# A change to a kernel

A Trainium2 kernel in raw Bass. Each change is traced through the code before it is run; then its result is given, and at the end why.

## The inputs

From the reference program:

~~~python
kernel_name = 'mk_gps_d1_gnn_r8_e74e28'
~~~

The reference program's inputs, by name, type and shape:

~~~text
x: float32 [6250, 256]
src: int32 [106250]
dst: int32 [106250]
edge_attr_16: float32 [106250, 16]
L0_gnn_W1: float32 [256, 256]
L0_gnn_b1: float32 [256]
L0_gnn_W2: float32 [256, 256]
L0_gnn_b2: float32 [256]
L0_gnn_eps: float32 [1]
L0_mix_wq: float32 [256, 256]
L0_mix_bq: float32 [256]
L0_mix_wk: float32 [256, 256]
L0_mix_bk: float32 [256]
L0_mix_wv: float32 [256, 256]
L0_mix_bv: float32 [256]
L0_mix_wo: float32 [256, 256]
L0_mix_bo: float32 [256]
L0_ffn_router_w: float32 [8, 256]
L0_ffn_w1: float32 [8, 256, 256]
L0_ffn_b1: float32 [8, 256]
L0_ffn_w2: float32 [8, 256, 256]
L0_ffn_b2: float32 [8, 256]
~~~

## The kernel

This version passes the check below. Parts that the changes do not touch are left out, as marked.

~~~python
from contextlib import ExitStack
import concourse.bass as bass
from concourse import mybir
F32 = mybir.dt.float32
F32R = mybir.dt.float32r
F16 = mybir.dt.float16
I32 = mybir.dt.int32
U32 = mybir.dt.uint32
ALU = mybir.AluOpType
ACT = mybir.ActivationFunctionType
AX_X = mybir.AxisListType.X
P = 128
D = 256
KH = D // P
N = 6250
NE = 8
HD = 32
TILES = -(-N // P)
LAST_ROWS = N - (TILES - 1) * P
SUPER = 2
STEPS = -(-TILES // SUPER)
E = 106250
J = 18
CUTS = 3
JC = J // CUTS
SEG = J * P
MAX_EXTRA = -(-E // SEG) - 1
CHUNKS = -(-E // (P * 32)) * 32
EDGES = CHUNKS * P + (MAX_EXTRA + 1) * SEG
NO_NODE = TILES * P
TABLE_SCALE = 2048.0
LN_EPS = 1e-5
NORM_EPS = 1e-6
LB = 8
LBATCHES = (TILES - 1) // LB
LN_GROUPS = [(0, 8), (8, 16), (16, 32), (32, TILES)]
LN_MOST = max(b - a for a, b in LN_GROUPS)
MAGIC = 0x5F3759DF
G_CHAIN = 32
CTL_CHUNKS = 7
CTL_CHAIN = CTL_CHUNKS + 12
PASSES = ((0, 0), (0, 1), (1, 0))
class Count:
    def __init__(self, sem, per):
        self.sem, self.per = sem, per
    def wait(self, eng, step, k):
        value = step * self.per + k
        if isinstance(value, int) and value <= 0:
            return
        eng.wait_ge(self.sem, value)
class Chain:
    def __init__(self, sem, per):
        self.sem, self.per, self.step, self.k = sem, per, 0, 0
    def begin(self, step):
        self.step, self.k = step, 0
    def inc(self, ins):
        ins.then_inc(self.sem, 1)
        self.k += 1
    def wait(self, eng):
        eng.wait_ge(self.sem, self.step * self.per + self.k)
def rows_of(tile):
    return LAST_ROWS if isinstance(tile, int) and tile == TILES - 1 else P
def tiles_of(step):
    return TILES - SUPER * step if isinstance(step, int) and step == STEPS - 1 else SUPER
def gps_layer(nc, x_d, src_d, dst_d, w, out_d):
    with ExitStack() as ctx:
        def sb(name, shape, dt=F32):
            return ctx.enter_context(nc.sbuf_tensor(name, shape, dt))
        def sem(name):
            return ctx.enter_context(nc.semaphore(name))
        xn_d = nc.dram_tensor("xn_scratch", [N, D], F32).ap()
        table_d = nc.dram_tensor("table_scratch", [N, 2 * D], F16).ap()
        ctl_d = nc.dram_tensor("control_scratch", [TILES, 2], I32).ap()
        rest_d = nc.dram_tensor("rest_scratch", [TILES * P, D], F32).ap()
        with nc.sbuf_tensor("lx", [P, TILES, D], F32) as lx:
# ... lines 76 to 112 left out
        def two(n, k=512):
            return area[:, n:n + k]
        def view(n):
            return two(n).rearrange("p (t c) -> p t c", t=2)
# ... lines 117 to 127 left out
        d_cur = ring32[:, 0:CHUNKS].bitcast(I32)
        d_next = ring32[:, CHUNKS:2 * CHUNKS].bitcast(I32)
        d_bad = ring32[:, 2 * CHUNKS:3 * CHUNKS]
        d_last = ring32[0:TILES, 3 * CHUNKS:4 * CHUNKS].bitcast(I32)
        d_row = ring32[0:TILES, 4 * CHUNKS:4 * CHUNKS + 2 * P].bitcast(I32).rearrange("p (n c) -> p n c", n=2)
        seg_ends = ring32[0:TILES, 4 * CHUNKS + 2 * P:4 * CHUNKS + 2 * P + MAX_EXTRA]
        ltab0 = 4 * CHUNKS + 2 * P + 64
        ltab = ring32[:, ltab0:ltab0 + 2 * LB * D].bitcast(F16).rearrange("p (b t h c) -> p b t h c", b=2, t=LB, h=2)
        lstat = sb("lstat", [P, TILES, 6])
        lmv = sb("lmv", [P, LN_MOST, 2])
        lv = sb("lv", [P, LN_MOST])
        lt = sb("lt", [P, LN_MOST])
        lrs = sb("lrs", [P, TILES])
        lnm = sb("lnm", [P, TILES])
        cs = sb("cs", [P, 16])
        ctl_i = sb("ctl_i", [P, 2], I32)
        row_i = sb("row_i", [P, 2], I32)
        ksm = sb("ksm", [P, KH, P // HD])
        ksum = sb("ksum", [P, KH])
# ... lines 147 to 177 left out
        bank = [ctx.enter_context(nc.psum_tensor(f"bank{i}", [P, 512], F32)) for i in range(8)]
# ... lines 179 to 181 left out
        s_bias, s_wload, s_wo = sem("bias_loaded"), [sem("weights_loaded0"), sem("weights_loaded1")], sem("wo_loaded")
        s_whi, s_wlo, s_wlo2 = sem("weight_hi"), sem("weight_lo"), sem("weight_lo_late")
        s_const, s_bprep = sem("constants"), sem("biases_prepared")
        s_dst, s_ctlchain, s_viol = sem("dst_loaded"), sem("control_chain"), sem("violations_summed")
        s_ctlo, s_ctl, s_most = sem("control_stored"), sem("control_loaded"), sem("control_complete")
# ... lines 187 to 189 left out
        s_xst = [sem(f"xn_stored{b}") for b in range(LBATCHES + 1)]
        s_lchain, s_lxn, s_lhi, s_llo = sem("ln_chain"), sem("ln_xn"), sem("ln_table_hi"), sem("ln_table_lo")
        s_lrs = sem("ln_scales")
        s_lout = [sem("ln_stored0"), sem("ln_stored1")]
        s_mt, s_mhi, s_mlo = sem("mix_transposed"), sem("mix_hi"), sem("mix_lo")
# ... lines 195 to 209 left out
        def count(name, per):
            return Count(sem(name), per)
# ... lines 212 to 233 left out
        def rows(s):
            return P if tiles_of(s) == SUPER else LAST_ROWS
        def super_rows(dram, s):
            if tiles_of(s) == 1:
                return dram[s * SUPER * P:N, :]
            return dram[bass.ds(s * (SUPER * P), SUPER * P), :].rearrange("(t p) c -> p t c", p=P)
        def super_buf(buf, s):
            return buf[0:LAST_ROWS, 0, :] if tiles_of(s) == 1 else buf
        def cut(buf, s):
            return buf[0:rows(s), 0:tiles_of(s)]
        def tokens(buf, s):
            return buf[:, :, 0:(SUPER * P if tiles_of(s) == SUPER else LAST_ROWS)]
        def halves(b):
            return b[:, :].rearrange("p (t c) -> p t c", t=2)
        ORDER = ["trans", "split", "l1 0", "gelu 0", "hot 0 0", "combT", "combcopy", "q", "loadxn", "qexp", "l1 1",
# ... lines 249 to 254 left out
        STAGE = {"a": ("loadxa", "hot", "agg", "h"), "p": ("loadxn",),
# ... lines 256 to 258 left out
        STAGE = {key: stage for stage, keys in STAGE.items() for key in keys}
        AHEAD = {"a": 1, "p": 1, "g": 0, "m": -1}
        LOOP_FROM = 2
        BESIDE_STEPS = 2
        TURNS = (STEPS - 1 - AHEAD["a"] - LOOP_FROM) // 2
        def main_program(eng, stage_fn):
            def step(n, u):
                for name in ORDER:
                    key, *arg = name.split()
                    ahead = AHEAD[STAGE[key]]
                    s = n + ahead
                    if isinstance(n, int) and not (BESIDE_STEPS if STAGE[key] == "a" else 0) <= s < STEPS:
                        continue
                    stage_fn(key, s, [int(n) for n in arg], (u + ahead) % 2)
# ... lines 273 to 276 left out
                    step(turn * 2 + (LOOP_FROM + b), b)
            for n in range(LOOP_FROM + 2 * TURNS, STEPS + 1):
                step(n, n % 2)
        weights = [([w["wk"], w["wv"]], "kv"), ([w["wq"], w["wg1"]], "q1"), ([w["wg2"]], "g2")]
        weights += [([w["we1"][e], w["we2"][e]], e) for e in (NE - 1, *range(NE - 1))]
        PIECES = [0]
        for sources, _ in weights:
            PIECES.append(PIECES[-1] + len(sources))
        EARLY_W = 3
        BESIDE = {1: ["w 3 0"], 3: ["w 3 1"]}
        for n in range(EARLY_W + 1, len(weights)):
            freed = LB * (n - EARLY_W)
            for i in range(2):
                BESIDE.setdefault(min(freed + 2 * i, TILES - 1), []).append(f"w {n} {i}")
        for j, names in {6: ["loadxa 0", "hot 0 0"], 13: ["agg 0 0"], 14: ["hot 0 1"], 23: ["agg 0 1", "loadxa 1"],
                         24: ["hot 1 0"], 33: ["agg 1 0"], 34: ["hot 1 1"], 43: ["agg 1 1"]}.items():
            BESIDE[j] = BESIDE.get(j, []) + names
        def mix_program(eng, tile_fn, weight_fn, stage_fn):
            def hook(j):
                for name in BESIDE.get(j, []):
                    key, *arg = name.split()
                    n = int(arg[0])
                    if key == "w":
                        weight_fn(n, int(arg[1]))
                    elif key == "loadxa":
                        stage_fn(key, n, [], n % 2)
                    else:
                        for part in range(CUTS):
                            stage_fn(key, n, [int(arg[1]), part], n % 2)
                        if key == "agg":
                            stage_fn("h", n, [int(arg[1])], n % 2)
            for j in range(TILES):
                tile_fn(j, j % 2)
                hook(j)
        def pair_program(eng, tile_fn, start=0):
            for u in range(start, 2):
                tile_fn(u, 0, u)
            with eng.Fori(1, TILES // 2) as r:
                for u in range(2):
                    tile_fn(r * 2 + u, r, u)
            for tile in range(TILES // 2 * 2, TILES):
                tile_fn(tile, tile // 2, tile % 2)
        def ln_tiles(b):
            return min(LB * (b + 1), TILES)
        def ln_batch(dram, b):
            if b == LBATCHES:
                return dram[b * LB * P:N, :]
            return dram[b * LB * P:(b + 1) * LB * P, :].rearrange("(t p) c -> p t c", p=P)
        def ln_x(b):
            return lx[0:LAST_ROWS, LB * b, :] if b == LBATCHES else lx[:, LB * b:LB * (b + 1), :]
        def beyond(j, k=TILES):
            return isinstance(j, int) and j >= k
        def wait_tile(eng, s, value):
            if not (isinstance(value, int) and value <= 0):
                eng.wait_ge(s, value)
        def parts(n, part):
            key = weights[n][1]
            if key == "kv":
                dst = [wkv[:, part, :, 0:D], wkv[:, part, :, D:2 * D]]
            elif key == "q1":
                dst = [wq[:, part], wg1[:, part]]
            elif key == "g2":
                dst = [wg2[:, part]]
            else:
                dst = [we1[:, part, key], we2[:, part, key]]
            return [(d, stage_w[:, n % 2, i * KH:(i + 1) * KH, :]) for i, d in enumerate(dst)]
        def staged(n):
            return [(source.rearrange("(k p) n -> p k n", p=P), stage_w[:, n % 2, i * KH:(i + 1) * KH, :])
                    for i, source in enumerate(weights[n][0])]
        def loaded_pieces(n):
            return sum(PIECES[i + 1] - PIECES[i] for i in range(n % 2, n + 1, 2))
        block = ctx.enter_context(nc.Block())
        @block.sync
        def _(sp):
            def load_w(n):
                if n >= 2:
                    sp.wait_ge(s_wlo, PIECES[n - 1])
                for source, to in staged(n):
                    sp.dma_start(to, source).then_inc(s_wload[n % 2], 16)
            for half in range(2):
                cut_ = slice(half * LB // 2, (half + 1) * LB // 2)
                sp.dma_start(lx[:, cut_, :], ln_batch(x_d, 0)[:, cut_]).then_inc(s_lx[half], 16)
            sp.dma_start(ln_x(1), ln_batch(x_d, 1)).then_inc(s_lx[2], 16)
            sp.dma_start(d_cur, dst_d[0:P * CHUNKS].rearrange("(p c) -> p c", p=P)).then_inc(s_dst, 16)
            sp.dma_start(d_next, dst_d[1:P * CHUNKS + 1].rearrange("(p c) -> p c", p=P)).then_inc(s_dst, 16)
            sp.dma_start(d_last, w["last_dst"].broadcast_to([TILES, CHUNKS])).then_inc(s_dst, 16)
            for b in range(2, LBATCHES):
                sp.dma_start(ln_x(b), ln_batch(x_d, b)).then_inc(s_lx[b + 1], 16)
            sp.wait_ge(s_lzero, 1)
            sp.dma_start(ln_x(LBATCHES), ln_batch(x_d, LBATCHES)).then_inc(s_lx[LBATCHES + 1], 16)
            load_w(0)
            for b in range(LBATCHES + 1):
                last = b == LBATCHES
                sp.wait_ge(s_llo, ln_tiles(b))
                rows16 = ltab[0:LAST_ROWS, b % 2, 0].rearrange("p h c -> p (h c)") if last else \
                    ltab[:, b % 2].rearrange("p t h c -> p t (h c)")
                sp.dma_start(ln_batch(table_d, b), rows16).then_inc(s_lout[b % 2], 16)
                if b == 1:
                    load_w(1)
                elif b == 2:
                    load_w(2)
                elif b == 3:
                    sp.wait_ge(s_ctlchain, CTL_CHAIN)
                    sp.dma_start(ctl_d, ctl_i[0:TILES, :]).then_inc(s_ctlo, 16)
                    sp.wait_ge(s_ctlo, 16)
                    sp.dma_start(control[:, :, :], ctl_d.rearrange("(o t) c -> o t c", o=1)).then_inc(s_ctl, 16)
            sp.wait_ge(s_most, 1)
            def start_of(tile):
                return sp.value_load(control[0:1, tile, 0:1] if isinstance(tile, int) else control[0:1, bass.ds(tile, 1), 0],
                                     min_val=0, max_val=E)
            def segment(dram, start):
                return dram[bass.ds(start, SEG)].rearrange("(p j) -> p j", p=P)
            extra = sp.value_load(most[0:1, 0:1], min_val=0, max_val=MAX_EXTRA)
            def table_complete():
                for b in range(2):
                    sp.wait_ge(s_lout[b], 16 * len(range(b, LBATCHES + 1, 2)))
                sp.sem_inc(s_table, 1)
            with sp.If(extra > 0):
# ... lines 395 to 399 left out
                with sp.Fori(0, extra) as k:
                    with sp.Fori(0, TILES) as tile:
                        start = start_of(tile)
                        sp.dma_start(idx_stage[:, 0, :], segment(src_d, start + (k * SEG + SEG))).then_inc(s_xidx, 16)
                        sp.dma_start(dst_stage[:, 0, :], segment(dst_d, start + (k * SEG + SEG))).then_inc(s_xdst, 16)
                        sp.dma_start(xa[:, 0, :], rest_d[bass.ds(tile * P, P), :]).then_inc(s_xbase, 16)
                        sp.wait_ge(s_xadd, 1)
# ... lines 407 to 409 left out
                        sp.sem_clear(s_xout)
            def indices(tile, r, u):
                start = start_of(tile)
                if not (isinstance(r, int) and r == 0):
                    sp.wait_ge(s_gath[u], r * (16 * J))
                    sp.sem_inc(s_gate, 1)
                    sp.wait_ge(c_rel.sem, tile - 1)
                    sp.sem_inc(s_gate, 1)
                sp.dma_start(idx_stage[:, u, :], segment(src_d, start)).then_inc(s_idx[u], 16)
                sp.dma_start(dst_stage[:, u, :], segment(dst_d, start)).then_inc(s_dstl[u], 16)
            sp.sem_inc(s_rest, 1)
            for tile in range(2):
                indices(tile, 0, tile)
            with sp.If(extra < 1):
                table_complete()
            sp.wait_ge(s_lxn, TILES)
            for b in range(LBATCHES + 1):
                sp.dma_start(ln_batch(xn_d, b), ln_x(b)).then_inc(s_xst[b], 16)
                if b == 1:
                    load_w(EARLY_W)
            load_w(EARLY_W + 1)
            sp.dma_start(wo[:, :, :], w["wo"].rearrange("(k p) n -> p k n", p=P)).then_inc(s_wo, 16)
            pair_program(sp, indices, 2)
        @block.gpsimd
        def _(pool):
            pool.memset(lx[:, TILES - 1, :], 0.0).then_inc(s_lzero, 1)
            for u in range(2):
                pool.memset(vf[:, u, :, P:P + 2], 1.0).then_inc(s_kv1, 1)
            pool.memset(ident[:, :], 0.0).then_inc(s_const, 1)
            pool.memset(headmask[:, :], 0.0).then_inc(s_const, 1)
            pool.memset(ones[:, :], 1.0).then_inc(s_const, 1)
            pool.iota(tile_base[:, :], [[P, TILES]], base=0, channel_multiplier=0,
# ... lines 442 to 457 left out
            def weight_lo(n):
                pool.wait_ge(s_whi, PIECES[n + 1])
                for (lo, whole), (hi, _) in zip(parts(n, 1), parts(n, 0)):
                    pool.tensor_tensor(out=lo, in0=whole, in1=hi.bitcast(F32), op=ALU.subtract).then_inc(s_wlo, 1)
            def table_lo(tile):
                t, b = tile % LB, tile // LB
                pool.wait_ge(s_lhi, tile + 1)
                pool.tensor_tensor(out=ltab[:, b % 2, t, 1, :], in0=lx[:, tile, :], in1=ltab[:, b % 2, t, 0, :],
                                   op=ALU.subtract).then_inc(s_llo, 1)
            for tile in range(TILES):
                table_lo(tile)
                if tile == 2 * LB - 1:
                    pool.wait_ge(s_ctlchain, CTL_CHUNKS)
                    for n in range(2):
                        pool.indirect_dma_start(
                            out=d_row[:, n, :], out_offset=None, in_=dst_d[0:(CHUNKS + 1) * P].rearrange("(c p) -> c p", p=P),
                            in_offset=bass.IndirectOffsetOnAxis(ap=row_i[0:TILES, n:n + 1].bitcast(U32), axis=0),
                            bounds_check=CHUNKS, oob_is_err=False).then_inc(s_row[n], 16)
                elif tile == 3 * LB - 1:
                    weight_lo(0)
                elif tile == 5 * LB - 1:
                    weight_lo(1)
            weight_lo(2)
            def gather(u, j, landed):
                pool.indirect_dma_start(
                    out=ring[:, u, j, :].bitcast(F32), out_offset=None, in_=table_d.bitcast(F32),
                    in_offset=bass.IndirectOffsetOnAxis(ap=idx_stage[:, u, j:j + 1].bitcast(U32), axis=0)).then_inc(landed, 16)
            pool.wait_ge(s_table, 1)
            pool.wait_ge(s_most, 1)
            extra = pool.value_load(most[0:1, 0:1], min_val=0, max_val=MAX_EXTRA)
            with pool.If(extra > 0):
# ... lines 489 to 494 left out
            def gathers(tile, r, u):
                pool.wait_ge(s_idx[u], r * 16 + 16)
                if not isinstance(r, int):
                    pool.sem_inc(s_grant, 1)
                if not (isinstance(r, int) and r == 0):
                    pool.wait_ge(c_agg.sem, tile - 1)
                    if not isinstance(r, int):
                        pool.sem_inc(s_grant, 1)
                for j in range(J):
                    gather(u, j, s_gath[u])
            pair_program(pool, gathers)
        @block.scalar
        def _(act):
            act.dma_start(bkv[:, 0, :], w["bk"].broadcast_to([P, D])).then_inc(s_bias, 16)
            act.dma_start(bkv[:, 1, :], w["bv"].broadcast_to([P, D])).then_inc(s_bias, 16)
            act.dma_start(bout[:, :], w["bg2"].broadcast_to([P, D])).then_inc(s_bias, 16)
            act.dma_start(bout2[:, :], w["bo"].broadcast_to([P, D])).then_inc(s_bias, 16)
            act.dma_start(bq[:, :], w["bq"]).then_inc(s_bias, 16)
            act.dma_start(bg1[:, :], w["bg1"]).then_inc(s_bias, 16)
            act.dma_start(be1[:, :, :], w["be1"]).then_inc(s_bias, 16)
            act.dma_start(be2[:, :], w["be2"]).then_inc(s_bias, 16)
            act.dma_start(eps1[:, :], w["eps"].broadcast_to([P, 1])).then_inc(s_bias, 16)
            act.dma_start(wr_f[:, :, :], w["wr"]).then_inc(s_bias, 16)
            def weight_hi(n):
                act.wait_ge(s_wload[n % 2], 16 * loaded_pieces(n))
                for hi, whole in parts(n, 0):
                    act.activation(hi, whole, ACT.Copy).then_inc(s_whi, 1)
            def weight_beside(n, i):
                act.wait_ge(s_wload[n % 2], 16 * loaded_pieces(n))
                if n > EARLY_W and i == 0:
                    b = n - EARLY_W - 1
                    act.wait_ge(s_mt, ln_tiles(b))
                    act.wait_ge(s_xst[b], 16)
                hi, whole = parts(n, 0)[i]
                act.activation(hi, whole, ACT.Copy).then_inc(s_whi, 1)
                if EARLY_W < n < len(weights) - 1 and i == 0:
                    act.wait_ge(s_wlo2, PIECES[n] - PIECES[EARLY_W])
                    for source, to in staged(n + 1):
                        act.dma_start(to, source).then_inc(s_wload[(n + 1) % 2], 16)
            def table_hi(tile):
                t, b = tile % LB, tile // LB
                if t == 0 and b >= 2:
                    act.wait_ge(s_lout[b % 2], 16 * (b // 2))
                act.wait_ge(s_lxn, tile + 1)
                act.activation(ltab[:, b % 2, t, 0, :], lx[:, tile, :], ACT.Copy).then_inc(s_lhi, 1)
            for n, (first, stop) in enumerate(LN_GROUPS):
                act.wait_ge(s_lrs, n + 1)
                for tile in range(first, stop):
                    act.activation(lx[:, tile, :], lx[:, tile, :], ACT.Identity,
                                   bias=lnm[:, tile:tile + 1], scale=lrs[:, tile:tile + 1]).then_inc(s_lxn, 1)
                    if tile > first:
                        table_hi(tile - 1)
                    if tile == 3 * LB - 2:
                        weight_hi(0)
                    elif tile == 5 * LB - 2:
                        weight_hi(1)
                table_hi(stop - 1)
            weight_hi(2)
            act.wait_ge(s_bias, 160)
            act.activation(wr[:, 0], wr_f[:, :, :], ACT.Copy).then_inc(s_wrs, 1)
            def split_mix(j, u):
                r = rows_of(j)
                act.wait_ge(s_mt, j + 1)
                wait_tile(act, s_kvp, j - 1)
                act.activation(mxT[:, u, 0, :, 0:r], halves(ps_mt[u])[:, :, 0:r], ACT.Copy,
                               scale=1.0 / TABLE_SCALE).then_inc(s_mhi, 1)
            def mix_tile(j, u):
                if not beyond(j + 2):
                    split_mix(j + 2, u)
                r = rows_of(j)
                act.wait_ge(s_kb, j + 1)
                wait_tile(act, s_kf, j - 1)
                act.activation(kr[0:r, u, :], kb[0:r, u, :], ACT.Relu, scale=-1.0).then_inc(s_kr, 1)
                act.wait_ge(s_kr, j + 1)
                act.activation(kr[0:r, u, :], kr[0:r, u, :], ACT.Exp, scale=-1.0).then_inc(s_ke, 1)
                wait_tile(act, s_kva, j - 1)
                act.activation(vf[0:r, u, :, 0:P], halves(ps_kvp[u])[0:r, 1, :].rearrange("p (k c) -> p k c", k=KH),
                               ACT.Copy).then_inc(s_vf, 1)
            def stage(key, s, arg, v):
                i = arg[0] if arg else None
                if key == "loadxn":
                    c_tx.wait(act, s, 0)
                    act.dma_start(super_buf(xn2, s), super_rows(xn_d, s)).then_inc(c_xn2.sem, 16)
                elif key == "loadxa":
                    if isinstance(s, int) and s == 0:
                        act.wait_ge(s_table, 1)
                        act.wait_ge(s_rest, 1)
                        act.wait_ge(s_xst[0], 16)
                        stage("loadxn", 0, [], 0)
                    c_h.wait(act, s, 0)
# ... lines 585 to 588 left out
                elif key == "gelu":
# ... lines 590 to 595 left out
                    c_l2.wait(act, s, i - 1)
                    act.activation(tokens(gT[:, i % 2, 0], s), tokens(halves(ps_l1[i % 2]), s), ACT.Copy).then_inc(c_ghi.sem, 1)
                elif key == "store" and not (isinstance(s, int) and s == 0):
                    c_add.wait(act, s, 0)
                    act.dma_start(super_rows(out_d, s - 1), super_buf(acc[:, 1 - v], s - 1)).then_inc(c_out.sem, 16)
                elif key == "combcopy":
                    c_ct.wait(act, s, 1)
                    n = SUPER * P if tiles_of(s) == SUPER else LAST_ROWS
                    act.activation(combT[:, 0:n], ps_l2[1][0:NE, 0:n], ACT.Copy).then_inc(c_ctc.sem, 1)
                elif key == "split":
                    c_x1.wait(act, s, 0)
# ... lines 607 to 609 left out
                    act.activation(tokens(xT[:, 0], s), tokens(halves(ps_g[0]), s), ACT.Copy,
                                   scale=1.0 / TABLE_SCALE).then_inc(c_xhi.sem, 1)
                    c_th.wait(act, s, 1)
                    c_w1.wait(act, s, 0)
                    act.activation(tokens(hT[:, 0], s), tokens(halves(ps_g[1]), s), ACT.Copy,
                                   scale=1.0 / TABLE_SCALE).then_inc(c_hhi.sem, 1)
                elif key == "qexp":
                    c_q.wait(act, s, 1)
# ... lines 618 to 624 left out
                elif key == "relu":
# ... lines 626 to 631 left out
                    c_o.wait(act, s, 0)
                    act.activation(tokens(rTs[:, 0], s), tokens(halves(ps_g[0]), s), ACT.Copy).then_inc(c_rhi.sem, 1)
                elif key == "spread":
                    c_nr.wait(act, s, 1)
                    r, nt = rows(s), tiles_of(s)
                    act.activation(ex[0:r, 0:nt].rearrange("p t (h c) -> p (t h) c", c=HD),
                                   rn8[0:r, 0:nt].rearrange("p t k h -> p (t k h)").rearrange("p (h o) -> p h o", o=1).broadcast_to(
                                       [r, nt * D // HD, HD]), ACT.Copy).then_inc(c_nx.sem, 1)
                elif key == "qsplit":
                    c_qs.wait(act, s, 1)
# ... lines 642 to 674 left out
        def _(pe):
# ... lines 676 to 678 left out
            def chunk_sum(u, j):
                return pe.matmul(ps_agg[:, :], onehot[:, u, j, :], ring[:, u, j, :], start=j == 0, stop=j == J - 1)
# ... lines 681 to 691 left out
            def transposes_mix(j, u):
                r = rows_of(j)
                wait_tile(pe, s_mlo, j - 1)
                for k in range(KH):
                    last = pe.transpose(halves(ps_mt[u])[:, k, 0:r], lx[0:r, j, k * P:(k + 1) * P], ident[0:r, 0:r])
                last.then_inc(s_mt, 1)
# ... lines 698 to 710 left out
            def accumulate_mix(j, u):
                r = rows_of(j)
                pe.wait_ge(s_kf, j + 1)
                pe.wait_ge(s_vf, j + 1)
                for k in range(KH):
                    last = pe.matmul(ps_kva[k][:, 0:P + 1], kf[0:r, u, k * P:(k + 1) * P], vf[0:r, u, k, 0:P + 1],
                                     start=isinstance(j, int) and j == 0, stop=isinstance(j, int) and j == TILES - 1,
                                     skip_group_check=True)
                last.then_inc(s_kva, 1)
            def mix_tile(j, u):
                late = isinstance(j, int) and j < 2
                if not beyond(j + 2) and not late:
                    transposes_mix(j + 2, u)
                project_mix(j, u)
                if late:
                    transposes_mix(j + 2, u)
                if not (isinstance(j, int) and j < 2):
                    accumulate_mix(j - 2, u)
            def product_T(bank_, weight, act_parts, s):
                for half in range(KH):
                    n = 0
                    for wp, ap in PASSES:
                        for k in range(KH):
                            last = pe.matmul(tokens(halves(bank_), s)[:, half], weight[:, wp, k, half * P:(half + 1) * P],
                                             tokens(act_parts[:, ap], s)[:, k], start=n == 0,
                                             stop=n == len(PASSES) * KH - 1, skip_group_check=True)
                            n += 1
                return last
            def product(bank_, pairs, s, t):
                r = rows(s)
                n = 0
                for act_parts, weight in pairs:
                    for wp, ap in PASSES:
                        for k in range(KH):
                            last = pe.matmul(halves(bank_)[0:r, t, :], act_parts[:, ap, k, t * P:t * P + r],
                                             weight[:, wp, k, :], start=n == 0,
                                             stop=n == len(pairs) * len(PASSES) * KH - 1, skip_group_check=True)
                            n += 1
                return last
            def transposes(bank_, src, s, ready=None):
                r = rows(s)
                for t in range(tiles_of(s)):
                    if ready:
                        ready.wait(pe, s, t + 1)
                    for k in range(KH):
                        last = pe.transpose(halves(bank_)[:, k, t * P:t * P + r], src[0:r, t, k * P:(k + 1) * P],
                                            ident[0:r, 0:r])
                return last
            def stage(key, s, arg, v):
# ... lines 760 to 847 left out
                elif key == "agg" and i < tiles_of(s):
# ... lines 849 to 853 left out
                    for j in range(part * JC, (part + 1) * JC):
                        last = chunk_sum(i, j)
                    if part == CUTS - 1:
                        last.then_inc(c_agg.sem, 1)
            pe.wait_ge(s_wlo, PIECES[1])
            pe.wait_ge(s_kv1, 2)
            pe.wait_ge(s_lxn, TILES)
            transposes_mix(0, 0)
            transposes_mix(1, 1)
            mix_program(pe, mix_tile, lambda n, i: None, stage)
            for j in range(TILES - 2, TILES):
                accumulate_mix(j, j % 2)
            pe.wait_ge(s_kvx, 3)
            for k in range(KH):
                last = pe.transpose(ps_g[0][:, k * P:(k + 1) * P], kvm[:, k, :], ident[:, :])
            last.then_inc(s_kvy, 1)
            pe.wait_ge(s_kvx, 6)
            pe.wait_ge(s_wo, 16)
            for k in range(KH):
                last = pe.matmul(halves(ps_g[1])[:, k, :], kvmT[:, k, :], wo[:, k, :], start=True, stop=True)
            last.then_inc(s_kvy, 1)
            pe.wait_ge(s_wlo, PIECES[EARLY_W])
            pe.wait_ge(s_wlo2, PIECES[-1] - PIECES[EARLY_W])
            pe.wait_ge(s_wrs, 2)
            pe.wait_ge(s_kvx, 7)
            main_program(pe, stage)
        @block.vector
        def _(dve):
            def rsqrt(v, y, t, inc, wait):
                inc(dve.tensor_scalar(y.bitcast(I32), v.bitcast(I32), 1, None, ALU.logical_shift_right))
                wait()
                inc(dve.tensor_scalar(y.bitcast(I32), y.bitcast(I32), -1.0, float(MAGIC), ALU.mult, ALU.add))
                for _ in range(3):
                    wait()
                    inc(dve.tensor_tensor(t, y, y, ALU.mult))
                    wait()
                    inc(dve.scalar_tensor_tensor(out=t, in0=t, scalar=-0.5, in1=v, op0=ALU.mult, op1=ALU.mult))
                    wait()
                    inc(dve.scalar_tensor_tensor(out=y, in0=t, scalar=1.5, in1=y, op0=ALU.add, op1=ALU.mult))
                wait()
            def small_values():
                dve.wait_ge(s_bias, 160)
                dve.tensor_tensor(bout[:, :], bout[:, :], bout2[:, :], ALU.add).then_inc(s_bprep, 1)
                dve.wait_ge(s_bprep, 1)
                dve.memset(bout2[:, :], 0.0).then_inc(s_bprep, 1)
                dve.tensor_scalar(nbq[:, :], bq[:, :], -1.0, None, ALU.mult).then_inc(s_bprep, 1)
                dve.tensor_scalar(bq1[:, :], bq[:, :], 1.0, None, ALU.add).then_inc(s_bprep, 1)
                dve.tensor_scalar(eps1[:, :], eps1[:, :], 1.0, None, ALU.add).then_inc(s_bprep, 1)
                dve.wait_ge(s_bprep, 5)
                dve.tensor_copy(own_scale[:, :], eps1[:, :]).then_inc(s_bprep, 1)
# ... lines 904 to 916 left out
            chain, stats_left = [0], []
            def l_inc(ins):
                ins.then_inc(s_lchain, 1)
                chain[0] += 1
            def l_wait():
                if stats_left:
                    tile_stats(stats_left.pop(0))
                dve.wait_ge(s_lchain, chain[0])
            T = TILES
            def control_chunks():
                dve.wait_ge(s_dst, 48)
                dve.wait_ge(s_const, 9 + P // HD)
                dve.tensor_tensor(d_bad, d_next, d_cur, ALU.is_lt).then_inc(s_ctlchain, 1)
                dve.wait_ge(s_ctlchain, 1)
                dve.tensor_reduce(cs[:, 4:5], d_bad, AX_X, ALU.add).then_inc(s_ctlchain, 1)
                dve.wait_ge(s_ctlchain, 2)
                for n in range(2):
                    dve.tensor_scalar(d_bad[0:T, :], d_last, cs[0:T, n:n + 1], None, ALU.is_lt).then_inc(s_ctlchain, 1)
                    dve.wait_ge(s_ctlchain, 3 + 2 * n)
                    dve.tensor_reduce(cs[0:T, 5 + n:6 + n], d_bad[0:T, :], AX_X, ALU.add).then_inc(s_ctlchain, 1)
                    dve.wait_ge(s_ctlchain, 4 + 2 * n)
                dve.tensor_copy(row_i[0:T, :], cs[0:T, 5:7]).then_inc(s_ctlchain, 1)
            def control_edges():
                k = CTL_CHUNKS
                for n in range(2):
                    dve.wait_ge(s_row[n], 16)
                    dve.tensor_scalar(d_bad[0:T, 0:P], d_row[:, n, :], cs[0:T, n:n + 1], None, ALU.is_lt).then_inc(s_ctlchain, 1)
                    dve.wait_ge(s_ctlchain, k + 1)
                    dve.tensor_reduce(cs[0:T, 7 + n:8 + n], d_bad[0:T, 0:P], AX_X, ALU.add).then_inc(s_ctlchain, 1)
                    dve.wait_ge(s_ctlchain, k + 2)
                    k += 2
                dve.scalar_tensor_tensor(out=cs[0:T, 9:11], in0=cs[0:T, 5:7], scalar=float(P), in1=cs[0:T, 7:9],
                                         op0=ALU.mult, op1=ALU.add).then_inc(s_ctlchain, 1)
                dve.wait_ge(s_viol, 1)
                dve.tensor_scalar(cs[0:T, 11:12], ps_g[2][0:T, 0:1], 0.5, None, ALU.is_lt).then_inc(s_ctlchain, 1)
                dve.wait_ge(s_ctlchain, k + 2)
                dve.tensor_tensor(cs[0:T, 12:13], cs[0:T, 10:11], cs[0:T, 9:10], ALU.subtract).then_inc(s_ctlchain, 1)
                dve.tensor_tensor(ctl_i[0:T, 0:1], cs[0:T, 9:10], cs[0:T, 11:12], ALU.mult).then_inc(s_ctlchain, 1)
                dve.wait_ge(s_ctlchain, k + 4)
                dve.tensor_scalar(d_bad[0:T, 0:MAX_EXTRA], seg_ends, cs[0:T, 12:13], None, ALU.is_lt).then_inc(s_ctlchain, 1)
                dve.wait_ge(s_ctlchain, k + 5)
                dve.tensor_reduce(cs[0:T, 13:14], d_bad[0:T, 0:MAX_EXTRA], AX_X, ALU.add).then_inc(s_ctlchain, 1)
                dve.wait_ge(s_ctlchain, k + 6)
                dve.scalar_tensor_tensor(out=cs[0:T, 14:15], in0=cs[0:T, 13:14], scalar=float(-MAX_EXTRA), in1=cs[0:T, 11:12],
                                         op0=ALU.add, op1=ALU.mult).then_inc(s_ctlchain, 1)
                dve.wait_ge(s_ctlchain, k + 7)
                dve.tensor_scalar(ctl_i[0:T, 1:2], cs[0:T, 14:15], float(MAX_EXTRA), None, ALU.add).then_inc(s_ctlchain, 1)
                assert k + 8 == CTL_CHAIN
            def control_most():
                dve.wait_ge(s_ctl, 16)
                dve.tensor_reduce(most[0:1, 0:1], control[0:1, :, 1], AX_X, ALU.max).then_inc(s_most, 1)
            def tile_stats(tile):
                if tile % LB == 0 or tile == LB // 2:
                    dve.wait_ge(s_lx[tile // LB + (tile > 0)], 16)
                dve.bn_stats(lstat[:, tile, :], lx[:, tile, :]).then_inc(s_lstat, 1)
            def scales(first, stop):
                nt = stop - first
                dve.wait_ge(s_lstat, stop)
                for t in range(nt):
                    l_inc(dve.bn_aggr(lmv[:, t, :], lstat[:, first + t, :]))
                l_wait()
                l_inc(dve.tensor_scalar(lv[:, 0:nt], lmv[:, 0:nt, 1], LN_EPS, TABLE_SCALE ** -2, ALU.add, ALU.mult))
                l_wait()
                rsqrt(lv[:, 0:nt], lrs[:, first:stop], lt[:, 0:nt], l_inc, l_wait)
                dve.scalar_tensor_tensor(out=lnm[:, first:stop], in0=lmv[:, 0:nt, 0], scalar=-1.0, in1=lrs[:, first:stop],
                                         op0=ALU.mult, op1=ALU.mult).then_inc(s_lrs, 1)
            between = {0: [control_chunks], 1: [control_edges], 3: [control_most, small_values]}
            for tile in range(*LN_GROUPS[0]):
                tile_stats(tile)
            for n, (first, stop) in enumerate(LN_GROUPS):
                if n + 1 < len(LN_GROUPS):
                    stats_left += range(*LN_GROUPS[n + 1])
                scales(first, stop)
                while stats_left:
                    tile_stats(stats_left.pop(0))
                for step in between.get(n, []):
# ... lines 993 to 995 left out
            def relative(u, tile):
                return dve.tensor_scalar(dst_rel[:, u, :], dst_stage[:, u, :],
                                         tile_base[:, tile:tile + 1] if isinstance(tile, int) else tile_base[:, bass.ds(tile, 1)],
                                         None, ALU.subtract)
            def onehots(u, c, n):
                for j in range(c, c + n):
                    last = dve.tensor_scalar(onehot[:, u, j, :], iota_h[:, :], dst_rel[:, u, j:j + 1], None, ALU.is_equal)
                return last
            def sum_part(part, r):
                return ps_agg[0:r, part * D:(part + 1) * D]
            extra = dve.value_load(most[0:1, 0:1], min_val=0, max_val=MAX_EXTRA)
            with dve.If(extra > 0):
                with dve.Fori(0, extra):
                    with dve.Fori(0, TILES) as tile:
                        dve.wait_ge(s_xdst, 16)
                        dve.sem_clear(s_xdst)
                        relative(0, tile).then_inc(s_xchain, 1)
                        dve.wait_ge(s_xchain, 1)
                        onehots(0, 0, J).then_inc(s_xhot, 1)
                        dve.wait_ge(s_xsum, 1)
                        dve.sem_clear(s_xsum)
                        dve.wait_ge(s_xbase, 16)
                        dve.sem_clear(s_xbase)
                        dve.tensor_tensor(xa[:, 0, :], sum_part(0, P), xa[:, 0, :], ALU.add).then_inc(s_xchain, 1)
                        dve.wait_ge(s_xchain, 2)
                        dve.sem_clear(s_xchain)
                        dve.tensor_tensor(xa[:, 0, :], sum_part(1, P), xa[:, 0, :], ALU.add).then_inc(s_xadd, 1)
                dve.memset(own_scale[:, :], 1.0).then_inc(s_bprep, 1)
            def weight_beside(n, i):
                dve.wait_ge(s_whi, PIECES[n] + i + 1)
                lo, whole = parts(n, 1)[i]
                dve.tensor_tensor(lo, whole, parts(n, 0)[i][0].bitcast(F32), ALU.subtract).then_inc(s_wlo2, 1)
            def split_mix(j, u):
                r = rows_of(j)
                dve.wait_ge(s_mhi, j + 1)
                dve.scalar_tensor_tensor(out=mxT[:, u, 1, :, 0:r], in0=halves(ps_mt[u])[:, :, 0:r], scalar=1.0 / TABLE_SCALE,
                                         in1=mxT[:, u, 0, :, 0:r].bitcast(F32), op0=ALU.mult,
                                         op1=ALU.subtract).then_inc(s_mlo, 1)
            def mix_tile(j, u):
                r = rows_of(j)
                dve.wait_ge(s_kvp, j + 1)
                wait_tile(dve, s_kf, j - 1)
                dve.tensor_tensor(kb[0:r, u, :], ps_kvp[u][0:r, 0:D], bkv[0:r, 0, :], ALU.add).then_inc(s_kb, 1)
                if not beyond(j + 2):
                    split_mix(j + 2, u)
                if not (isinstance(j, int) and j == 0):
                    features_mix(j - 1, 1 - u)
            def features_mix(j, u):
                r = rows_of(j)
                dve.wait_ge(s_ke, j + 1)
                wait_tile(dve, s_kva, j - 1)
                dve.scalar_tensor_tensor(out=kf[0:r, u, :], in0=kb[0:r, u, :], scalar=0.0, in1=kr[0:r, u, :],
                                         op0=ALU.max, op1=ALU.add).then_inc(s_kf, 1)
            gchain = Chain(s_gchain, G_CHAIN)
            def gate():
                dve.sem_inc(s_gate, 1)
            def lo_part(parts_, whole, s):
                return dve.tensor_tensor(tokens(parts_[:, 1], s), tokens(whole, s), tokens(parts_[:, 0], s).bitcast(F32), ALU.subtract)
            def stage(key, s, arg, v):
                i = arg[0] if arg else None
                r, nt = rows(s), tiles_of(s)
# ... lines 1057 to 1065 left out
                elif key == "h" and i < nt:
                    c_xa.wait(dve, s, 16)
                    if i == 0:
                        gate()
                        with dve.If(extra > 0):
                            c_rest.wait(dve, s, 16)
                            dve.scalar_tensor_tensor(out=cut(xa, s), in0=cut(xa, s), scalar=eps1[0:r, 0:1], in1=cut(h[v], s),
                                                     op0=ALU.mult, op1=ALU.add).then_inc(c_xr.sem, 1)
                            c_xr.wait(dve, s, 1)
                            gate()
                    c_th.wait(dve, s, -1)
                    c_agg.wait(dve, s, i + 1)
                    dve.scalar_tensor_tensor(out=h[v][0:r, i, :], in0=xa[0:r, i, :], scalar=own_scale[0:r, 0:1],
                                             in1=sum_part(0, r), op0=ALU.mult, op1=ALU.add).then_inc(c_hp.sem, 1)
                    c_hp.wait(dve, s, i + 1)
                    dve.tensor_tensor(h[v][0:r, i, :], sum_part(1, r), h[v][0:r, i, :], ALU.add).then_inc(c_h.sem, 1)
# ... lines 1082 to 1084 left out
                elif key == "add":
                    c_l2.wait(dve, s, i + 1)
                    c_accb.wait(dve, s, 1) if i == 0 else c_add.wait(dve, s, i)
                    for t in range(nt):
                        last = dve.scalar_tensor_tensor(out=acc[0:r, v, t, :], in0=halves(ps_l2[i % 2])[0:r, t, :],
# ... lines 1090 to 1173 left out
                    def over(ap, n):
                        return ap[0:r, 0:nt].rearrange("p (t o) -> p t o", o=1).broadcast_to([r, nt, n])
# ... lines 1176 to 1216 left out
def kernel(x, src, dst, edge_attr_16, L0_gnn_W1, L0_gnn_b1, L0_gnn_W2, L0_gnn_b2, L0_gnn_eps, L0_mix_wq, L0_mix_bq,
# ... lines 1218 to 1222 left out
    def columns(v):
        return np.ascontiguousarray(np.asarray(v).reshape(-1, KH, P).transpose(2, 0, 1))
# ... lines 1225 to 1240 left out
    aps = {k: nc.dram_tensor(f"in_{k}", list(a.shape), mybir.dt.from_np(a.dtype), kind="ExternalInput").ap()
           for k, a in arrays.items()}
    out = nc.dram_tensor("out", [N, D], F32, kind="ExternalOutput").ap()
# ... lines 1244 to 1247 left out
~~~

## The check

Each version is built for the chip and then run in the instruction-level simulator with its race detector on. The run must end, and the outputs must be finite and agree with the reference within bounds. A version can fail by a data race, a semaphore race, a deadlock, NaN or inf, wrong values, a read of memory that it has not written, or a refusal by the build. The simulator fills memory that was never written with NaN and refuses most reads of bytes that still belong to an earlier tile.

## Change 1, to the kernel above

~~~diff
--- before.py
+++ after.py
@@ -134,7 +134,7 @@
         ltab0 = 4 * CHUNKS + 2 * P + 64
         ltab = ring32[:, ltab0:ltab0 + 2 * LB * D].bitcast(F16).rearrange("p (b t h c) -> p b t h c", b=2, t=LB, h=2)
         lstat = sb("lstat", [P, TILES, 6])
-        lmv = sb("lmv", [P, LN_MOST, 2])
+        lmv = sb("lmv", [P, TILES, 2])
         lv = sb("lv", [P, LN_MOST])
         lt = sb("lt", [P, LN_MOST])
         lrs = sb("lrs", [P, TILES])
@@ -283,21 +283,20 @@
         for sources, _ in weights:
             PIECES.append(PIECES[-1] + len(sources))
         EARLY_W = 3
-        BESIDE = {1: ["w 3 0"], 3: ["w 3 1"]}
-        for n in range(EARLY_W + 1, len(weights)):
-            freed = LB * (n - EARLY_W)
+        BESIDE = {6: ["loadxa 0", "hot 0 0"], 13: ["agg 0 0"], 14: ["hot 0 1"], 23: ["agg 0 1", "loadxa 1"],
+                  24: ["hot 1 0"], 33: ["agg 1 0"], 34: ["hot 1 1"], 43: ["agg 1 1"]}
+        for n in range(EARLY_W, len(weights)):
             for i in range(2):
-                BESIDE.setdefault(min(freed + 2 * i, TILES - 1), []).append(f"w {n} {i}")
-        for j, names in {6: ["loadxa 0", "hot 0 0"], 13: ["agg 0 0"], 14: ["hot 0 1"], 23: ["agg 0 1", "loadxa 1"],
-                         24: ["hot 1 0"], 33: ["agg 1 0"], 34: ["hot 1 1"], 43: ["agg 1 1"]}.items():
-            BESIDE[j] = BESIDE.get(j, []) + names
+                at = max(1, LB * (n - EARLY_W)) + 2 * i
+                for key, j in (("hi", at), ("lo", at + 2)) + ((("load", at + 3),) if i == 1 else ()):
+                    BESIDE.setdefault(min(j, TILES - 1), []).append(f"{key} {n} {i}")
         def mix_program(eng, tile_fn, weight_fn, stage_fn):
             def hook(j):
                 for name in BESIDE.get(j, []):
                     key, *arg = name.split()
                     n = int(arg[0])
-                    if key == "w":
-                        weight_fn(n, int(arg[1]))
+                    if key in ("hi", "lo", "load"):
+                        weight_fn(key, n, int(arg[1]))
                     elif key == "loadxa":
                         stage_fn(key, n, [], n % 2)
                     else:
@@ -308,10 +307,10 @@
             for j in range(TILES):
                 tile_fn(j, j % 2)
                 hook(j)
-        def pair_program(eng, tile_fn, start=0):
+        def pair_program(eng, tile_fn, start=0, loop_from=1):
             for u in range(start, 2):
                 tile_fn(u, 0, u)
-            with eng.Fori(1, TILES // 2) as r:
+            with eng.Fori(loop_from, TILES // 2) as r:
                 for u in range(2):
                     tile_fn(r * 2 + u, r, u)
             for tile in range(TILES // 2 * 2, TILES):
@@ -357,13 +356,13 @@
                 cut_ = slice(half * LB // 2, (half + 1) * LB // 2)
                 sp.dma_start(lx[:, cut_, :], ln_batch(x_d, 0)[:, cut_]).then_inc(s_lx[half], 16)
             sp.dma_start(ln_x(1), ln_batch(x_d, 1)).then_inc(s_lx[2], 16)
-            sp.dma_start(d_cur, dst_d[0:P * CHUNKS].rearrange("(p c) -> p c", p=P)).then_inc(s_dst, 16)
-            sp.dma_start(d_next, dst_d[1:P * CHUNKS + 1].rearrange("(p c) -> p c", p=P)).then_inc(s_dst, 16)
-            sp.dma_start(d_last, w["last_dst"].broadcast_to([TILES, CHUNKS])).then_inc(s_dst, 16)
             for b in range(2, LBATCHES):
                 sp.dma_start(ln_x(b), ln_batch(x_d, b)).then_inc(s_lx[b + 1], 16)
             sp.wait_ge(s_lzero, 1)
             sp.dma_start(ln_x(LBATCHES), ln_batch(x_d, LBATCHES)).then_inc(s_lx[LBATCHES + 1], 16)
+            sp.dma_start(d_cur, dst_d[0:P * CHUNKS].rearrange("(p c) -> p c", p=P)).then_inc(s_dst, 16)
+            sp.dma_start(d_next, dst_d[1:P * CHUNKS + 1].rearrange("(p c) -> p c", p=P)).then_inc(s_dst, 16)
+            sp.dma_start(d_last, w["last_dst"].broadcast_to([TILES, CHUNKS])).then_inc(s_dst, 16)
             load_w(0)
             for b in range(LBATCHES + 1):
                 last = b == LBATCHES
@@ -375,7 +374,7 @@
                     load_w(1)
                 elif b == 2:
                     load_w(2)
-                elif b == 3:
+                elif b == 4:
                     sp.wait_ge(s_ctlchain, CTL_CHAIN)
                     sp.dma_start(ctl_d, ctl_i[0:TILES, :]).then_inc(s_ctlo, 16)
                     sp.wait_ge(s_ctlo, 16)
@@ -422,14 +421,16 @@
                 indices(tile, 0, tile)
             with sp.If(extra < 1):
                 table_complete()
+            load_w(EARLY_W)
+            load_w(EARLY_W + 1)
             sp.wait_ge(s_lxn, TILES)
             for b in range(LBATCHES + 1):
+                wait_tile(sp, s_mt, LB * b - LB // 2)
                 sp.dma_start(ln_batch(xn_d, b), ln_x(b)).then_inc(s_xst[b], 16)
-                if b == 1:
-                    load_w(EARLY_W)
-            load_w(EARLY_W + 1)
+                if b in (2, 3):
+                    indices(b, 1, b % 2)
             sp.dma_start(wo[:, :, :], w["wo"].rearrange("(k p) n -> p k n", p=P)).then_inc(s_wo, 16)
-            pair_program(sp, indices, 2)
+            pair_program(sp, indices, 2, 2)
         @block.gpsimd
         def _(pool):
             pool.memset(lx[:, TILES - 1, :], 0.0).then_inc(s_lzero, 1)
@@ -466,14 +467,14 @@
                                    op=ALU.subtract).then_inc(s_llo, 1)
             for tile in range(TILES):
                 table_lo(tile)
-                if tile == 2 * LB - 1:
+                if tile == 3 * LB + 2:
                     pool.wait_ge(s_ctlchain, CTL_CHUNKS)
                     for n in range(2):
                         pool.indirect_dma_start(
                             out=d_row[:, n, :], out_offset=None, in_=dst_d[0:(CHUNKS + 1) * P].rearrange("(c p) -> c p", p=P),
                             in_offset=bass.IndirectOffsetOnAxis(ap=row_i[0:TILES, n:n + 1].bitcast(U32), axis=0),
                             bounds_check=CHUNKS, oob_is_err=False).then_inc(s_row[n], 16)
-                elif tile == 3 * LB - 1:
+                elif tile == 4 * LB - 1:
                     weight_lo(0)
                 elif tile == 5 * LB - 1:
                     weight_lo(1)
@@ -519,18 +520,19 @@
                 act.wait_ge(s_wload[n % 2], 16 * loaded_pieces(n))
                 for hi, whole in parts(n, 0):
                     act.activation(hi, whole, ACT.Copy).then_inc(s_whi, 1)
-            def weight_beside(n, i):
-                act.wait_ge(s_wload[n % 2], 16 * loaded_pieces(n))
-                if n > EARLY_W and i == 0:
-                    b = n - EARLY_W - 1
-                    act.wait_ge(s_mt, ln_tiles(b))
-                    act.wait_ge(s_xst[b], 16)
-                hi, whole = parts(n, 0)[i]
-                act.activation(hi, whole, ACT.Copy).then_inc(s_whi, 1)
-                if EARLY_W < n < len(weights) - 1 and i == 0:
-                    act.wait_ge(s_wlo2, PIECES[n] - PIECES[EARLY_W])
-                    for source, to in staged(n + 1):
-                        act.dma_start(to, source).then_inc(s_wload[(n + 1) % 2], 16)
+            def weight_beside(key, n, i):
+                if key == "hi":
+                    act.wait_ge(s_wload[n % 2], 16 * loaded_pieces(n))
+                    if n > EARLY_W and i == 0:
+                        b = n - EARLY_W - 1
+                        act.wait_ge(s_mt, ln_tiles(b))
+                        act.wait_ge(s_xst[b], 16)
+                    hi, whole = parts(n, 0)[i]
+                    act.activation(hi, whole, ACT.Copy).then_inc(s_whi, 1)
+                elif key == "load" and n + 2 < len(weights):
+                    act.wait_ge(s_wlo2, PIECES[n + 1] - PIECES[EARLY_W])
+                    for source, to in staged(n + 2):
+                        act.dma_start(to, source).then_inc(s_wload[n % 2], 16)
             def table_hi(tile):
                 t, b = tile % LB, tile // LB
                 if t == 0 and b >= 2:
@@ -544,7 +546,7 @@
                                    bias=lnm[:, tile:tile + 1], scale=lrs[:, tile:tile + 1]).then_inc(s_lxn, 1)
                     if tile > first:
                         table_hi(tile - 1)
-                    if tile == 3 * LB - 2:
+                    if tile == 4 * LB - 2:
                         weight_hi(0)
                     elif tile == 5 * LB - 2:
                         weight_hi(1)
@@ -860,7 +862,7 @@
             pe.wait_ge(s_lxn, TILES)
             transposes_mix(0, 0)
             transposes_mix(1, 1)
-            mix_program(pe, mix_tile, lambda n, i: None, stage)
+            mix_program(pe, mix_tile, lambda key, n, i: None, stage)
             for j in range(TILES - 2, TILES):
                 accumulate_mix(j, j % 2)
             pe.wait_ge(s_kvx, 3)
@@ -973,14 +975,14 @@
                 nt = stop - first
                 dve.wait_ge(s_lstat, stop)
                 for t in range(nt):
-                    l_inc(dve.bn_aggr(lmv[:, t, :], lstat[:, first + t, :]))
+                    l_inc(dve.bn_aggr(lmv[:, first + t, :], lstat[:, first + t, :]))
                 l_wait()
-                l_inc(dve.tensor_scalar(lv[:, 0:nt], lmv[:, 0:nt, 1], LN_EPS, TABLE_SCALE ** -2, ALU.add, ALU.mult))
+                l_inc(dve.tensor_scalar(lv[:, 0:nt], lmv[:, first:stop, 1], LN_EPS, TABLE_SCALE ** -2, ALU.add, ALU.mult))
                 l_wait()
                 rsqrt(lv[:, 0:nt], lrs[:, first:stop], lt[:, 0:nt], l_inc, l_wait)
-                dve.scalar_tensor_tensor(out=lnm[:, first:stop], in0=lmv[:, 0:nt, 0], scalar=-1.0, in1=lrs[:, first:stop],
+                dve.scalar_tensor_tensor(out=lnm[:, first:stop], in0=lmv[:, first:stop, 0], scalar=-1.0, in1=lrs[:, first:stop],
                                          op0=ALU.mult, op1=ALU.mult).then_inc(s_lrs, 1)
-            between = {0: [control_chunks], 1: [control_edges], 3: [control_most, small_values]}
+            between = {2: [control_chunks], 3: [small_values, control_edges, control_most]}
             for tile in range(*LN_GROUPS[0]):
                 tile_stats(tile)
             for n, (first, stop) in enumerate(LN_GROUPS):
@@ -1003,6 +1005,7 @@
                 return last
             def sum_part(part, r):
                 return ps_agg[0:r, part * D:(part + 1) * D]
+            dve.wait_ge(s_most, 1)
             extra = dve.value_load(most[0:1, 0:1], min_val=0, max_val=MAX_EXTRA)
             with dve.If(extra > 0):
                 with dve.Fori(0, extra):
@@ -1021,7 +1024,9 @@
                         dve.sem_clear(s_xchain)
                         dve.tensor_tensor(xa[:, 0, :], sum_part(1, P), xa[:, 0, :], ALU.add).then_inc(s_xadd, 1)
                 dve.memset(own_scale[:, :], 1.0).then_inc(s_bprep, 1)
-            def weight_beside(n, i):
+            def weight_beside(key, n, i):
+                if key != "lo":
+                    return
                 dve.wait_ge(s_whi, PIECES[n] + i + 1)
                 lo, whole = parts(n, 1)[i]
                 dve.tensor_tensor(lo, whole, parts(n, 0)[i][0].bitcast(F32), ALU.subtract).then_inc(s_wlo2, 1)
~~~

### Trace

1. Hunks in the diff's order.
- `lmv`: `LN_MOST` (17) slots become `TILES` (49), which is 136 B to 392 B per partition, +256 B.
- `BESIDE`: "w" becomes "hi", "lo" and "load" entries with shifted tile numbers. `mix_program` passes `key`.
- `pair_program` gains `loop_from`.
- SP: the three `s_dst` loads move after all lx loads. The control store and load move from b=3 to b=4.
- SP: `load_w(3)` and `load_w(4)` move ahead of `s_lxn`. xn stores wait on `s_mt`. `indices(2)` and `indices(3)` go between stores; the loop starts at r=2.
- Pool: row gather at tile 26, `weight_lo(0)` at tile 31.
- ACT: `weight_beside` is split by key. `weight_hi(0)` moves to tile 30.
- PE: the lambda takes three arguments.
- DVE: `lmv` is indexed by `first + t`; `between` is reordered; a wait on `s_most` is added; `weight_beside` acts only on "lo".

2. Constants. N=6250 gives TILES=49, LAST_ROWS=106, STEPS=25, LBATCHES=6, CHUNKS=832. There are 11 weight groups and PIECES = 0,2,4,5,7,9,11,13,15,17,19,21. The growth of 256 B is small and the full total cannot be formed from the printed lines.

3. `lmv`. Group 3 writes `lmv[:, 32..48]` and then reads `lmv[:, 32:49, 1]`, seventeen slots into `lv[:, 0:17]`. The `l_wait()` between them covers all the `bn_aggr` increments. The `lnm` operation reads `lmv[:, first:stop, 0]`, the same slots, and groups no longer reuse them. Shapes match, and nothing unwritten is read.

4. Can the moved control work lock up with the table pipeline? `control_chunks` now follows `scales(16, 32)`, which has already raised `s_lrs` to 3. It waits for `s_dst` 48, from loads that SP issues after `s_lzero` and before any wait on `s_llo`. Seven increments reach CTL_CHUNKS.
Pool waits for that after `table_lo(26)`, which needs ACT tiles only up to 26, within group 2. ACT's tile 24 needs `s_lout[1] >= 16`, the store of b=1, which SP issues after 16 `s_llo`. This closes.

5. `weight_lo(0)` at tile 31 against SP's `load_w(2)` at b=2, which waits `s_wlo >= PIECES[1]` = 2. SP has already issued the b=2 store.
Pool must reach tile 31, needing ACT's `table_hi(31)` in batch 3, whose buffer condition is the b=1 store. ACT runs `weight_hi(0)` at tile 30 after `s_wload[0] >= 32`, and `load_w(0)` was issued before the batch loop. So SP goes on.
ACT tile 32 needs `s_lout[0] >= 32`, the b=0 and b=2 stores, both issued. Tile 40 needs b=1 and b=3; b=3 follows once `s_llo` reaches 32. `weight_hi(1)` at tile 38 needs `load_w(1)`, issued at b=1. No cycle.

6. At b=4 SP stores, then waits CTL_CHAIN. ACT's tile 48 needs `s_lout[0] >= 48`, from b=0, 2 and 4, and the b=4 store precedes that wait. DVE runs `small_values`, then `control_edges`, then `control_most`. Lines 904 to 916 are left out; where the second `s_wrs` increment is made is not printed.
If DVE waited there for ACT's post-loop work, would that cycle? ACT's `weight_hi(2)` needs `load_w(2)`, issued at b=2, and `table_hi(48)` needs the b=4 store. Neither needs CTL_CHAIN, so even that placement ends. `s_row` comes from pool tile 26. The left-out PE lines that raise `s_viol` cannot be checked.

7. `most`. `control_most` now directly precedes the `value_load` of the same bytes on DVE, apart from lines 993 to 995. The added `dve.wait_ge(s_most, 1)` orders them. The Trainium skill's VectorE page warns that same-engine read-after-write needs a semaphore, and here it has one.

8. Aliasing in `ring32`: d_cur through d_row end below `ltab0` = 3648, and ltab ends at 7744. Gathers into `ring` wait for `s_table` and `s_most`. `s_most` follows the last control reads, and `s_table` follows the ltab stores. The later control work is therefore still finished before its bytes are overwritten.

9. `load_w(3)` waits `s_wlo >= 4` and `load_w(4)` waits 5. Pool issues both before its own wait on `s_table`; SP issues `table_complete` first when `extra < 1`. No wait closes on itself. Stage slots 1 and 0 are free, because each lo subtraction followed its hi copy through `s_whi`.

10. New `BESIDE` by hand.
- n=3: hi at 1 and 3, lo at 3 and 5, load at 6.
- n=4: hi at 8 and 10, lo at 10 and 12, load at 13.
- n=7: hi at 32 and 34, lo at 34 and 36, load at 37.
- n=9 and n=10: all clamped to 48, in order hi, lo, hi, lo.
"load 3 1" loads group 5 into slot 1 after `s_wlo2 >= 2`, so both subtractions of group 3 have read that slot. "load 8 1" loads group 10; "load 9 1" is a no-op because 11 < 11 is false.
ACT at hook 6 waits for DVE's hook 5. DVE tile 5 needs ACT's `split_mix(7)` in tile 5 and `s_ke` 5, both earlier in ACT's stream. At hook 48 DVE waits for `s_whi`, while ACT has no load there to wait on DVE. This closes.

11. Are lx bytes overwritten too early? ACT's hi for n=4 waits `s_mt >= 8` and `s_xst[0]`; n=10 waits 49 and `s_xst[6]`. The lo write comes after `s_whi` of that piece, hence after the same waits. Pool's table reads lie before `s_wlo` 5, hence before `load_w(4)` and hi 4.

12. The SP stores: values -4, 4, 12, 20, 28, 36, 44. Store 0 goes unblocked, so ACT's "loadxa 0" at tile 6 gets `s_xst[0]`. PE raises `s_mt` to 12 in tile 9, 20 in tile 17, 44 in tile 41. The hi steps need `s_xst[1]` at 16, `[2]` at 24, `[3]` at 32, `[4]` at 40, and the rest at 48; every store's `s_mt` threshold falls earlier.

13. Could the inserted `indices` block a store? After store 2, `indices(2, 1, 0)` waits `s_gath[0] >= 288` (18 gathers of 16) and `c_rel >= 1`. Those gathers need the first index loads, the table and `s_most`. The relative step belongs to "hot 0 0" at tile 6; its body is left out. Store 3 then goes well before ACT's tile 32.
`indices(3, 1, 1)` waits `s_gath[1] >= 288` and `c_rel >= 2`, with "hot 0 1" at tile 14. Its consumer is "hot 1 1" at tile 34, and that of tile 2 is "hot 1 0" at 24. Pool's gather of tile 2 waits `s_idx[0] >= 32` and `c_agg >= 1`, met after PE's "agg 0 0" at tile 13. No consumer precedes its producer.

14. The loop `Fori(2, 24)` covers tiles 4 to 47, then tile 48. With 0 to 3 peeled, each tile is loaded once, and `s_gate` gets the same number of increments. The integer form of `start_of` already serves tiles 0 and 1, so operand forms are known. `idx_stage` slot 0 is rewritten only after `s_gath[0]`, and `dst_stage` after `c_rel`.

15. Later reads of `xn_d` in the main program: "loadxa 1" reads rows 256 to 511, inside batch 0's 1024 rows, already waited. ACT's hi waits cover `s_xst[0]` to `s_xst[6]` before its main program. The delayed stores leave no unordered DRAM read among the printed lines.

16. Weighing: no cycle, no unordered overwrite and no count mismatch appears. The riskiest new accesses are the peeled `indices(2)` and `indices(3)` between stores that ACT waits for, and they close through `s_gath`, `c_rel` and tiles 6 and 14. Residual risk is in the left-out stage and PE lines and in space. The forecast is a pass.

Verdict before the run: it passes the check (chance of passing: 87 in 100).

### Result

The version passed the check. It also gave the right result on a Trainium2 chip.

## Why change 1 passed

A near version failed with a data race:

~~~text
RaceCondition: Single-core race (core 0)
WRITE(lmv) without proper synchronization with prior op READ(lmv) which is DVE instruction #37, but this WRITE is only synchronized with DVE instructions through #36.
Prior Instruction I-6114 : DVE TensorScalarPtr wait:S[ln_chain]>=20 out=[dt.float32@lnm_set:[[49, 128], [1, 8]]] in=[dt.float32@lmv_set:[[34, 128], [2, 8]], -1, dt.float32@lrs_set:[[49, 128], [1, 8]]] op0=AluOpType.mult reverse0=False op1=AluOpType.mult reverse1=False apply_transpose=False is_tensor_scalar_addr=False is_scalar_tensor_tensor=True is_tensor_tensor_scan=False negate_second_output=False  update:S[ln_scales]++1
[cut]
~~~

From that version to this one:

~~~diff
--- before.py
+++ after.py
@@ -135,5 +135,5 @@
         ltab = ring32[:, ltab0:ltab0 + 2 * LB * D].bitcast(F16).rearrange("p (b t h c) -> p b t h c", b=2, t=LB, h=2)
         lstat = sb("lstat", [P, TILES, 6])
-        lmv = sb("lmv", [P, LN_MOST, 2])
+        lmv = sb("lmv", [P, TILES, 2])
         lv = sb("lv", [P, LN_MOST])
         lt = sb("lt", [P, LN_MOST])
@@ -976,10 +976,10 @@
                 dve.wait_ge(s_lstat, stop)
                 for t in range(nt):
-                    l_inc(dve.bn_aggr(lmv[:, t, :], lstat[:, first + t, :]))
+                    l_inc(dve.bn_aggr(lmv[:, first + t, :], lstat[:, first + t, :]))
                 l_wait()
-                l_inc(dve.tensor_scalar(lv[:, 0:nt], lmv[:, 0:nt, 1], LN_EPS, TABLE_SCALE ** -2, ALU.add, ALU.mult))
+                l_inc(dve.tensor_scalar(lv[:, 0:nt], lmv[:, first:stop, 1], LN_EPS, TABLE_SCALE ** -2, ALU.add, ALU.mult))
                 l_wait()
                 rsqrt(lv[:, 0:nt], lrs[:, first:stop], lt[:, 0:nt], l_inc, l_wait)
-                dve.scalar_tensor_tensor(out=lnm[:, first:stop], in0=lmv[:, 0:nt, 0], scalar=-1.0, in1=lrs[:, first:stop],
+                dve.scalar_tensor_tensor(out=lnm[:, first:stop], in0=lmv[:, first:stop, 0], scalar=-1.0, in1=lrs[:, first:stop],
                                          op0=ALU.mult, op1=ALU.mult).then_inc(s_lrs, 1)
             between = {2: [control_chunks], 3: [small_values, control_edges, control_most]}
@@ -1006,4 +1006,5 @@
             def sum_part(part, r):
                 return ps_agg[0:r, part * D:(part + 1) * D]
+            dve.wait_ge(s_most, 1)
             extra = dve.value_load(most[0:1, 0:1], min_val=0, max_val=MAX_EXTRA)
             with dve.If(extra > 0):
~~~

The easiest place to break was group 0's hand-over to group 1 in `scales`. The `lnm` operation reads `lmv` after group 0's last `l_wait()`, and the next `l_wait()` comes only after group 1's `bn_aggr` writes.

In the old kernel `control_chunks` ran after group 0 and waited on later DVE work. The change moves it to `between` key 2. Group 1's eight `bn_stats` are all issued inside group 0's 13 `l_wait()` calls, before `lnm`, so `dve.wait_ge(s_lstat, stop)` does not cover `lnm` either. For groups 1 and 2, 3 and 4 stats remain after it, and their `s_lstat` wait does cover it.

The near version shows this. I-6114 waits `ln_chain>=20` (8 `bn_aggr`, 1 `tensor_scalar`, 11 in `rsqrt`) and reads eight entries with `lmv` row 34 = 17 x 2, so it is group 0's read. The unsynchronized writer is not printed; likely it is group 1's first `bn_aggr` into `lmv[:, t, :]`.

Here `lmv[:, first + t, :]` in a `[P, TILES, 2]` buffer makes group 1 write slots 8 to 15 while the read covers 0 to 7. The deciding rule comes from the message: a DVE write over an earlier DVE read needs a wait that covers that read, or an explicit drain between them. The added `s_most` wait orders `control_most` before `value_load`; no run shows it missing alone.

The trace in hindsight. The forecast was right. Step 3 decided it with "groups no longer reuse them", but it leaned on `l_wait()` and did not notice that none stands between `lnm` and group 1's `bn_aggr`, nor that moving `control_chunks` removed group 0's old guard. The last step ranked the peeled `indices` as riskiest, not this hand-over.

Step 4 is false in "needs ACT tiles only up to 26": `table_hi(26)` is issued after tile 27's activation, still in group 2, so its conclusion stands. Step 15 places "loadxa 1" in the main program; `BESIDE` runs it at tile 23 of the mix program, where the wait on `s_xst[0]` made at "loadxa 0" still precedes it.

Steps 6 and 13 rested partly on left-out PE and `stage` lines. The pass settles, for the simulated inputs, the open doubts on space, `s_viol` and the peeled loads; the stated chip run adds a right result there. The `extra > 0` path is not shown as run.

To carry over. When work between two reuses of a DVE scratch buffer is moved, check that a remaining wait covers the last reader before the next write; otherwise give each group its own slots.
